# A change to a kernel

A Trainium2 kernel in raw Bass. Each change is traced through the code before it is run; then its result is given, and at the end why.

## The inputs

From the reference program:

~~~python
kernel_name = 'mk_cond_resid_d4_seqx_r4_10edf6'
~~~

The reference program's inputs, by name, type and shape:

~~~text
x: float32 [32, 64, 512]
itok_Bx257_0_4111: int32 [32, 257]
itok_B_37_3939: int32 [32]
itok_B_0_7: int32 [32]
itok_B_0_3: int32 [32]
itok_B_0_6: int32 [32]
L0_cond_Wq: float32 [512, 512]
L0_cond_Wk: float32 [256, 512]
L0_cond_Wv: float32 [256, 512]
L0_cond_Wo: float32 [512, 512]
L0_cond_q_norm_scale: float32 [64]
L0_cond_k_norm_scale: float32 [64]
L0_cond_k_blocks: float32 [4112, 4, 16, 64]
L0_cond_v_blocks: float32 [4112, 4, 16, 64]
L1_cond_weights: float32 [8, 64, 64]
L2_cond_W_base: float32 [512, 512]
L2_cond_Wt: float32 [512, 512]
L2_cond_A: float32 [4, 16, 512]
L2_cond_B_w: float32 [4, 512, 16]
L2_cond_Wp: float32 [512, 512]
L2_cond_scaling: float32 [4]
L3_cond_W: float32 [512, 512]
L3_cond_A: float32 [8, 16, 512]
L3_cond_Bm: float32 [8, 512, 16]
L3_cond_scalings: float32 [8]
~~~

## The kernel

This version passes the check below. Parts that the changes do not touch are left out, as marked.

~~~python
import concourse.bass as bass
from concourse import mybir
from contextlib import ExitStack
import numpy as np
NB, NT, D = 32, 64, 512
G, HD = 4, 64
BLOCK, WINDOW, NSLOT = 16, 256, 257
NPOOL = 16 * NSLOT
TILES = NB // 2
C = D // 128
WS = 21
NW = 5
WX = WS + NW
WK = WS * BLOCK
CH = 3
KP = WK // CH
SP_ = KP // BLOCK
NE2, NE3, RANK = 4, 8, 16
STAGES = 3
WINDOWS = 5
NONE = 1 << 20
NEG = 1.0e30
SHIFT = 271
WIN_COLS = 32 * WS
TABLE_ROWS = NB * NSLOT + WS - WS + 4
_WIDTHS = [[("ident", 128), ("same_batch", 128), ("of3", NE3)],
           [("order", NW * NW * NB), ("off", 1), ("toff", NW * BLOCK), ("code", 1), ("ones", NB)],
           [("inv", 32), ("tpos", 1), ("win", 1)]]
CONST, NCONST = {}, [0, 0, 0]
# ... lines 30 to 35 left out
    def put(name, a):
        k, c, w = CONST[name]
        t[k][:a.shape[0], c:c + w] = a.reshape(a.shape[0], w)
# ... lines 39 to 57 left out
def after(eng, sem, value):
    if value > 0:
        eng.wait_ge(sem, value)
def build(nc, xt, xtok, kvrows, wkv, wq, wo, qs, ks, w1, wbn, wt, a2t, b2t, wpt, s2, w3, a3t, b3t, s3,
          table, kvl, subj, ad2, ad3, const, constf, conste, masks, out):
    f32, i32, f16, f32r = mybir.dt.float32, mybir.dt.int32, mybir.dt.float16, mybir.dt.float32r
    ALU, ACT, AX = mybir.AluOpType, mybir.ActivationFunctionType, mybir.AxisListType.X
    ctx = ExitStack()
    with ctx:
        def sb(name, shape, dt=f32):
            return ctx.enter_context(nc.sbuf_tensor(name, shape, dt))
        def sem(name):
            return ctx.enter_context(nc.semaphore(name))
        newkv = nc.dram_tensor("newkv", [NB * NT + 1, 2 * G * HD], f32).ap()
        newkv_t = newkv[1:NB * NT + 1, :].rearrange("(n p) f -> n p f", p=128)
        utab2 = nc.dram_tensor("utab2", [NE3 * NE2, RANK, 2, 512], f32).ap()
        utab3 = nc.dram_tensor("utab3", [NE3, RANK, 2, 512], f32).ap()
        ttab2 = nc.dram_tensor("ttab2", [NE2, 128, C, 2 * RANK], f32).ap()
        ttab3 = nc.dram_tensor("ttab3", [NE3, 128, C, 2 * RANK], f32).ap()
        wtab = nc.dram_tensor("wtab", [8, NT, NT], f32).ap()
        cst = [sb("cst", [128, NCONST[0]]), sb("cst_few", [NB, NCONST[1]]), sb("cst_first", [128, NCONST[2]])]
        def con(name, rows=128):
            k, c, w = CONST[name]
            return cst[k][0:rows, c:c + w]
        ident = con("ident")
        wq_s = [sb(f"wq_{w}", [128, C, 512], f32r) for w in ("hi", "lo")]
        wo_s = [sb(f"wo_{w}", [128, C, 512], f32r) for w in ("hi", "lo")]
        wf_s = [sb(f"wf_{w}", [128, C, 512], f32r) for w in ("hi", "lo")]
# ... lines 86 to 91 left out
        def part(rows, words, dt=f32):
            v = windows[0:rows, at[0]:at[0] + words]
            at[0] += words
            return v if dt == f32 else v.bitcast(dt)
# ... lines 96 to 132 left out
        qt_s = [sb(f"qt_s{i}", [128, 512]) for i in range(2)]
# ... lines 134 to 136 left out
        w1i = [sb(f"w1i{i}", [128, 128]) for i in range(2)]
# ... lines 138 to 150 left out
        def early(name, shape, dt=f32):
            return early_ctx.enter_context(nc.sbuf_tensor(name, shape, dt))
# ... lines 153 to 164 left out
        x1 = sb("x1", [128, 512])
        usel = [sb(f"usel{i}", [128, 2, 512], f32r) for i in range(2)]
        xo = [sb(f"xo{i}", [128, 512]) for i in range(2)]
        zh, zl = sb("zh", [128, 128], f32r), sb("zl", [128, 128], f32r)
# ... lines 169 to 172 left out
        mask = [sb(f"mask{i}", [128, WK]) for i in range(3)]
        ot_s = [sb(f"ot_{w}", [128, 4, 128], f32r) for w in ("hi", "lo")]
        xtok_s = stage[0]
        x2 = sb("x2", [128, 2, C, 128], f32r)
        x2_s = [x2[:, i] for i in range(2)]
        tsel = [sb(f"tsel{i}", [128, C, 4, 2 * RANK], f32r) for i in range(2)]
        u2p = [[x2[:, i].rearrange("p c t -> p (c t)") for i in range(2)],
               [ot_s[i][:].rearrange("p k t -> p (k t)") for i in range(2)],
               [tsel[i][:].rearrange("p c v r -> p (c v r)") for i in range(2)],
               [u2c[i].bitcast(f32r) for i in range(2)]]
        b3p = [prob[2][:].rearrange("p g k -> p (g k)")[:, 512 * i:512 * i + 512].bitcast(f32r) for i in range(2)]
        banks = ctx.enter_context(nc.psum_tensor("banks", [128, 8, 512], f32))
        bank = [banks[:, i] for i in range(8)]
        sbk = bank[0:4]
        tb = bank[4:6]
        ob = bank[6]
        gb = bank[7]
        names = """l_first l_const l_few l_kvc l_kv l_ad l_scale l_table l_wbn l_w3 l_low l_wt l_wpt l_low3 l_w1tab
            set_dve zeroed row0_stored slot_ready blk_ready blkd_ready blkrow_mm blkrow_ev covered same_ready later_ready
            lose_mm wcode_ready win_mm rows_ready idx_ready tab_ready scale_ready sin_done qtab_ready meta_ready w1_ident
            ka_mm k_sq k_vc k_ss k_ms k_rstd k_t2 k_n k_rot
            wb_ident w3_ident split_hi split_lo up_mm up_ev t2_mm t2_hi t2_ev t3_mm t3_hi t3_ev ct_mm ct_ev u2f_mm u2f_ev
            b3_scaled b3_hi b3_parts b3_stored comb_mm comb_ev u2_hi u2_parts wf_mm wf_hi wf_ev u_stored
            l_xtok xq_hi xq_lo q_mm q_sq q_ss q_ms q_rstd q_t2 q_n q_rot qt_mm qt_ev
            kt_mm kt_ev s_mm negs_ready exp_done rinv_ready norm_done pt_mm pt_ev pv_mm ot_hi ot_lo
            wo_mm x1_ready l1_mm x2_hi x2_lo z_mm z_clear z_hi z_ready out_mm xo_ready""".split()
        S = {n: sem(n) for n in names}
        l_wkv = [sem(f"l_wkv{i}") for i in range(C)]
        l_stage = [sem(f"l_stage{i}") for i in range(STAGES)]
        l_xt = [sem(f"l_xt{i}") for i in range(4)]
        l_mask = [sem(f"l_mask{i}") for i in range(3)]
        l_w1 = [sem(f"l_w1{i}") for i in range(2)]
        l_tsel = [sem(f"l_tsel{i}") for i in range(2)]
        l_usel = [sem(f"l_usel{i}") for i in range(2)]
        kv_stored = [sem(f"kv_stored{i}") for i in range(2)]
        stored = [sem(f"stored{i}") for i in range(2)]
        kv_in = [sem(f"kv_in{i}") for i in range(WINDOWS)]
        block = ctx.enter_context(nc.Block())
        splits = [(w[0][:, c], w[1][:, c], src[:, c]) for w, src in ((wq_s, wq), (wo_s, wo)) for c in range(C)]
        PAIRS = TILES // 2
        HW = WX * NB // 2
        HR = WIN_COLS // 2
        def x_count(t):
            return 1 if t == 0 else 4 + t // 4 + (1 if t % 4 else 0)
        def table_half(eng, w, a):
            lo, hi = (nscale[w][:, 32 * h:32 * h + 32].unsqueeze(1).to_broadcast([128, TILES, 32]) for h in (0, 1))
            if a == 0:
                eng.tensor_tensor(costab[w][:, :, 0:32], cosx[:], lo, ALU.mult)
                return eng.tensor_tensor(costab[w][:, :, 32:64], cosx[:], hi, ALU.mult)
            eng.tensor_tensor(sintab[w][:, :, 32:64], sinx[:], lo, ALU.mult)
            return eng.tensor_tensor(sintab[w][:, :, 0:32], nsinx[:], hi, ALU.mult)
        def qb(t):
            return gb if t == 0 else sbk[3]
        def kpair(i):
            return banks[:, 2 * (i % 3):2 * (i % 3) + 2]
        @block.sync
        def _(sp):
            sp.dma_start(wkv_s[:, 0], wkv[:, 0]).then_inc(l_wkv[0], 16)
            sp.dma_start(xt_s[0][:], xt[0]).then_inc(l_xt[0], 16)
            for c in range(1, C):
                sp.dma_start(wkv_s[:, c], wkv[:, c]).then_inc(l_wkv[c], 16)
            for i in range(1, 4):
                sp.dma_start(xt_s[i][:], xt[i]).then_inc(l_xt[i], 16)
            for w, src in (("q", qs), ("k", ks)):
                sp.dma_start(nscale[w][:], src.partition_broadcast(128)).then_inc(S["l_scale"], 16)
            def load_split(k):
                after(sp, S["split_lo"], k - STAGES + 1)
                sp.dma_start(stage[k % STAGES][:], splits[k][2]).then_inc(l_stage[k % STAGES], 16)
            def load_keys_x(i):
                for n in (2 * i + 4, 2 * i + 5):
                    sp.wait_ge(S["ka_mm"], n - 3)
                    if n == 4:
                        sp.wait_ge(S["xq_lo"], 1)
                    sp.dma_start(xt_s[n % 4][:], xt[n]).then_inc(l_xt[n % 4], 16)
            def store_pair(i):
                sp.wait_ge(S["k_rot"], i + 1)
                sp.wait_ge(S["k_vc"], i + 1)
                for a in range(2):
                    sp.dma_start(newkv_t[2 * i + a], kvo[i % 2][:, a]).then_inc(kv_stored[i % 2], 16)
            def load_rows(dst, src, name):
                for c in range(C):
                    sp.dma_start(dst[:, c], src[:, c]).then_inc(S[name], 16)
            def spread_rows():
                sp.wait_ge(S["rows_ready"], 1)
                for s in range(SP_):
                    sp.dma_start(idx_all[BLOCK * s:BLOCK * s + BLOCK].rearrange("p (k c) b -> p k c b", k=2),
                                 rows.rearrange("p k (c s b) -> p k c s b", c=CH, s=SP_)[:, :, :, s, :]).then_inc(S["idx_ready"], 16)
# ... lines 260 to 288 left out
            def load_x(t):
                if t < 4:
                    sp.wait_ge(S["ka_mm"], TILES)
                else:
                    sp.wait_ge(S["xq_lo"], t - 3)
                sp.dma_start(xt_s[t % 4][:], xt[t]).then_inc(l_xt[t % 4], 16)
            def load_mask(b):
                after(sp, S["negs_ready"], 4 * (b - 2))
                o = sp.value_load(offi[0:1, b:b + 1], min_val=0, max_val=SHIFT)
                sp.dma_start(mask[b % 3][:], masks[:, bass.ds(o, WK)]).then_inc(l_mask[b % 3], 16)
            def load_tile(t):
                i = t % 2
                after(sp, S["l1_mm"], t - 1)
                for u in range(2):
                    s = sp.value_load(subj_s[0:1, 2 * t + u:2 * t + u + 1], min_val=0, max_val=7)
                    h = slice(64 * u, 64 * u + 64)
                    sp.dma_start(w1i[i][h, h], wtab[bass.ds(s, 1)].rearrange("a c n -> (a c) n")).then_inc(l_w1[i], 16)
                after(sp, S["out_mm"], t - 1)
                if t == 0:
                    sp.wait_ge(S["wf_mm"], C)
                for u in range(2):
# ... lines 310 to 315 left out
                    for l, tab, a in ((0, utab2, a23), (1, utab3, a3)):
                        sp.dma_start(usel[i][64 * u + 32 * l:64 * u + 32 * l + 32].bitcast(f32),
                                     tab[bass.ds(a, 1)].to_broadcast([2, RANK, 2, 512])).then_inc(l_usel[i], 16)
            def store_out(t):
                sp.wait_ge(S["xo_ready"], t + 1)
                sp.dma_start(out[t], xo[t % 2][:]).then_inc(stored[t % 2], 16)
            sp.wait_ge(S["meta_ready"], 2)
            load_x(1)
# ... lines 324 to 341 left out
            def store_tables():
                for j in range(NE3 // 2):
                    sp.wait_ge(S["u2_parts"], j + 1)
                    for v in range(2):
                        sp.dma_start(utab2[8 * j:8 * j + 8, :, v], u2p[j][v].bitcast(f32)).then_inc(S["u_stored"], 16)
                sp.wait_ge(S["u_stored"], 16 * 11)
                sp.wait_ge(S["b3_stored"], 32)
            for k in range(NB):
                t = k // 2
                if k >= 1 and k + 2 < NB:
                    load_mask(k + 2)
                if k == 1:
                    store_tables()
                    load_tile(0)
                if k % 2 == 0:
                    if t >= 2:
                        store_out(t - 2)
                    if k:
                        load_tile(t)
                    if t + 4 < TILES:
                        load_x(t + 4)
                    after(sp, S["x1_ready"], t)
                    sp.dma_start(xtok_s[:], xtok[t]).then_inc(S["l_xtok"], 16)
            store_out(TILES - 2)
            store_out(TILES - 1)
            for i in range(2):
                sp.wait_ge(stored[i], 8 * TILES)
        @block.gpsimd
        def _(pool):
            P = nc.gpsimd
            P.memset(half[:], -0.5)
            P.memset(qt_s[1][:], 0.0)
            for i in range(2):
                P.memset(w1i[i][:], 0.0)
            P.memset(psum_p[0][:], 0.0).then_inc(S["zeroed"], 1)
            pool.wait_ge(S["zeroed"], 1)
            P.dma_start(newkv[0:1, :], qt_s[1][127:128]).then_inc(S["row0_stored"], 16)
            pool.wait_ge(S["slot_ready"], 1)
            for i in range(2):
                P.indirect_dma_start(blk_i[i][:], None, table, bass.IndirectOffsetOnAxis(ap=slots[:, i:i + 1], axis=0),
                                     bounds_check=NB * NSLOT + 3, oob_is_err=False).then_inc(S["l_table"], 16)
            pool.wait_ge(S["l_table"], 32)
            P.tensor_copy(blk[:, 0:WS], blk_i[0][:])
            P.tensor_copy(blk[:, WS:WX], blk_i[1][:, 0:NW]).then_inc(S["blk_ready"], 1)
            pool.wait_ge(S["blk_ready"], 1)
            pool.wait_ge(S["l_const"], 16)
            P.tensor_tensor(blkd.rearrange("p (s b) -> p s b", b=NB), blk[:].unsqueeze(2).to_broadcast([NB, WX, NB]),
                            con("ident", NB)[:, 0:NB].unsqueeze(1).to_broadcast([NB, WX, NB]), ALU.mult).then_inc(S["blkd_ready"], 1)
            def root(w, value, i):
                pool.wait_ge(S[w + "_ms"], value)
                P.tensor_tensor(rstd[i][:], ms[:], half[:], ALU.pow).then_inc(S[w + "_rstd"], 1)
            def split_low(k):
                pool.wait_ge(S["split_hi"], k + 1)
                P.tensor_tensor(splits[k][1], stage[k % STAGES][:], splits[k][0].bitcast(f32), ALU.subtract).then_inc(S["split_lo"], 1)
# ... lines 396 to 401 left out
            root("k", 3, 0)
            pool.wait_ge(S["blkrow_ev"], 2)
            for j in range(NW - 2, NW):
                last = P.tensor_scalar(same[:, j, :], blkrow, blk[:, WS + j:WS + j + 1], None, ALU.is_equal)
            last.then_inc(S["same_ready"], 1)
            split_low(0)
            root("k", 4, 0)
# ... lines 409 to 413 left out
            def gather(b, new):
                i = b % WINDOWS
                if new:
                    pool.wait_ge(kv_in[i], 96 * (b // WINDOWS) + 48)
                for c in range(CH):
                    P.indirect_dma_start(
                        kv_s[i][:, c, :], None, newkv if new else kvrows,
                        bass.IndirectOffsetOnAxis(ap=idx_all[:, new * CH + c, b:b + 1], axis=0),
                        bounds_check=NB * NT if new else NPOOL * BLOCK - 1, oob_is_err=False,
                    ).then_inc(kv_in[i], 16)
# ... lines 424 to 428 left out
            gather(1, 0)
            pool.wait_ge(S["row0_stored"], 16)
            for i in range(2):
                pool.wait_ge(kv_stored[i], 32 * (PAIRS // 2))
# ... lines 433 to 437 left out
            def root_query(t):
                root("q", t + 1, 1)
            for k in range(NB):
# ... lines 441 to 447 left out
                if k + 4 < NB:
                    pool.wait_ge(S["pv_mm"], k)
                    gather(k + 4, 0)
                if k % 2 == 0 and k // 2 + 1 < TILES:
                    root_query(k // 2 + 1)
        @block.scalar
        def _(act):
            A = nc.scalar
# ... lines 456 to 460 left out
            def xq_high(t):
                act.wait_ge(l_xt[t % 4], 16 * x_count(t))
                after(act, S["q_mm"], t)
                A.activation(xq_s[0][:], xt_s[t % 4][:], ACT.Copy).then_inc(S["xq_hi"], 1)
# ... lines 465 to 469 left out
            def key_pair(i):
                act.wait_ge(S["ka_mm"], 2 * i + 2)
                after(act, S["k_ss"], i)
                A.activation(sq[:].rearrange("p (a g) d -> p a g d", a=2),
                             kpair(i)[:, :, 0:256].rearrange("p a (g d) -> p a g d", g=G), ACT.Square).then_inc(S["k_sq"], 1)
                after(act, kv_stored[i % 2], 32 * (i // 2))
                A.activation(kvo[i % 2][:, :, 256:512], kpair(i)[:, :, 256:512], ACT.Copy).then_inc(S["k_vc"], 1)
            def split_high(k):
                act.wait_ge(l_stage[k % STAGES], 16 * (k // STAGES + 1))
                A.activation(splits[k][0], stage[k % STAGES][:], ACT.Copy).then_inc(S["split_hi"], 1)
            def evac(dst, src, ready, done, value=1):
                act.wait_ge(S[ready], value)
                A.activation(dst, src, ACT.Copy).then_inc(S[done], 1)
# ... lines 483 to 510 left out
            def keys_ev(b):
                for p in range(2):
                    act.wait_ge(S["kt_mm"], 2 * b + p + 1)
                    after(act, S["s_mm"], 4 * (b - 2) + 2 * p + 2)
                    A.activation(kt_s[b % 2][p][:], sbk[p][:, 0:WK], ACT.Copy).then_inc(S["kt_ev"], 1)
            def exps(b, g):
                act.wait_ge(S["negs_ready"], 4 * b + g + 1)
                after(act, S["norm_done"], 4 * (b - 2) + g + 1)
                pr = prob[b % 3][:, g, :]
                A.activation(pr, pr, ACT.Exp, bias=negmax[:, g:g + 1], scale=-1.0,
                             accum_out=psum_p[b % 2][:, g:g + 1]).then_inc(S["exp_done"], 1)
            def probs_ev(b, g):
                act.wait_ge(S["pt_mm"], 4 * b + g + 1)
                after(act, S["pv_mm"], b)
                A.activation(pt_s[g][:], tb[g % 2][0:KP, 0:CH * 128].rearrange("p (c q) -> p c q", c=CH),
                             ACT.Copy).then_inc(S["pt_ev"], 1)
            def attn_high(t):
                act.wait_ge(S["pv_mm"], 2 * t + 2)
                after(act, S["wo_mm"], t)
                if t == 0:
                    act.wait_ge(S["u_stored"], 16 * 11)
                A.activation(ot_s[0][:].rearrange("p k (u t) -> p u k t", u=2), ob[:].rearrange("p (u k t) -> p u k t", u=2, k=4),
                             ACT.Copy).then_inc(S["ot_hi"], 1)
            def query_square(t):
                act.wait_ge(S["q_mm"], t + 1)
                after(act, S["q_ss"], t)
                if t == 1:
                    act.wait_ge(S["k_ss"], PAIRS)
                A.activation(sq[:], qb(t)[:].rearrange("p (h d) -> p h d", h=8), ACT.Square).then_inc(S["q_sq"], 1)
            def queries_ev(t):
                act.wait_ge(S["qt_mm"], t + 1)
                after(act, S["s_mm"], 8 * (t - 1))
                A.activation(qt_s[t % 2][:], sbk[2][:], ACT.Copy).then_inc(S["qt_ev"], 1)
            def mixed_high(t):
                act.wait_ge(S["l1_mm"], t + 1)
                after(act, S["out_mm"], t)
                if t == 0:
                    act.wait_ge(S["u_stored"], 16 * 11)
                A.activation(x2_s[0], gb[:].rearrange("p (c t) -> p c t", c=C), ACT.Copy).then_inc(S["x2_hi"], 1)
            def out_ev(t):
                act.wait_ge(S["out_mm"], t + 1)
                after(act, stored[t % 2], 16 * (t // 2))
                A.activation(xo[t % 2][:], gb[:], ACT.Copy).then_inc(S["xo_ready"], 1)
            def fold_high(k):
                act.wait_ge(S["wf_mm"], k + 1)
                A.activation(wf_s[0][:, k], (gb if k else ob)[:], ACT.Copy).then_inc(S["wf_hi"], 1)
            queries_ev(0)
            evac(t3tab[:, :, :, 0].rearrange("p e c r -> p c e r"), tb[1][:].rearrange("p (c e r) -> p c e r", c=C, e=NE3), "t3_mm", "t3_hi")
            evac(ct[:], tb[0][:, 0:64], "ct_mm", "ct_ev")
            keys_ev(0)
            act.wait_ge(S["u2f_mm"], 1)
            A.activation(u2f, gb[:], ACT.Copy, scale=s2_s[:]).then_inc(S["u2f_ev"], 1)
            for g in range(G):
                exps(0, g)
# ... lines 565 to 592 left out
                        mixed_high(t - 1)
                    else:
                        fold_high(2)
                    if t + 1 < TILES:
                        queries_ev(t + 1)
                    if n < NB:
                        keys_ev(n)
                    probs_ev(k, 0)
                    probs_ev(k, 1)
                    if t == 0:
                        fold_high(3)
                    if t + 2 < TILES:
                        xq_high(t + 2)
                    probs_ev(k, 2)
                    probs_ev(k, 3)
                    if n < NB:
                        for g in range(G):
                            exps(n, g)
            attn_high(TILES - 1)
            out_ev(TILES - 2)
            mixed_high(TILES - 1)
            out_ev(TILES - 1)
        @block.vector
        def _(dve):
            V = nc.vector
            n_set = [0]
            def link(ins):
                n_set[0] += 1
                ins.then_inc(S["set_dve"], 1)
                dve.wait_ge(S["set_dve"], n_set[0])
            dve.wait_ge(S["l_kvc"], 16)
            link(V.tensor_scalar(kvc[:, 1:2], kvc[:, 0:1], 4, None, ALU.arith_shift_right))
            V.tensor_copy(kvcf[:, 1:2], kvc[:, 0:1])
            link(V.tensor_copy(kvcf[:, 0:1], kvc[:, 1:2]))
            link(V.tensor_scalar(kvcf[:, 2:3], kvcf[:, 0:1], -16.0, 0.0, ALU.add, ALU.max))
            dve.wait_ge(S["l_first"], 16)
            V.tensor_tensor(kvcf[:, 3:4], kvcf[:, 2:3], con("win", NB), ALU.add)
            link(V.tensor_tensor(kvcf[:, 4:5], kvcf[:, 0:1], con("win", NB), ALU.add))
            V.tensor_copy(slots[:], kvcf[:, 3:5]).then_inc(S["slot_ready"], 1)
            link(V.scalar_tensor_tensor(kvcf[:, 5:6], kvcf[:, 0:1], -16.0, kvcf[:, 1:2], ALU.mult, ALU.add))
            dve.wait_ge(S["l_kv"], 16)
# ... lines 634 to 641 left out
            MAGIC = 1.5 * 2.0 ** 23
# ... lines 643 to 651 left out
            link(V.scalar_tensor_tensor(turns[:], rest[:], -1.0, rest[:], ALU.mult, ALU.max))
            V.tensor_scalar(turns[:], turns[:], -1.0, float(np.pi / 2), ALU.mult, ALU.add).then_inc(S["tab_ready"], 1)
            dve.wait_ge(S["l_few"], 16)
            link(V.tensor_scalar(wt_tok[:], con("toff", NB), kvcf[:, 5:6], None, ALU.subtract))
            link(V.tensor_scalar(wt_ge[:], wt_tok[:], 0.0, None, ALU.is_ge))
            link(V.scalar_tensor_tensor(cover[:], wt_tok[:], float(NT), wt_ge[:], ALU.is_lt, ALU.mult))
            V.scalar_tensor_tensor(code[:], wt_tok[:], con("code", NB), cover[:], ALU.add, ALU.mult).then_inc(S["covered"], 1)
            dve.wait_ge(S["l_scale"], 32)
            V.tensor_scalar(nscale["q"][:], nscale["q"][:], 1.0, None, ALU.add)
            V.tensor_scalar(nscale["k"][:], nscale["k"][:], 1.0, None, ALU.add).then_inc(S["scale_ready"], 1)
            dve.wait_ge(S["scale_ready"], 1)
            dve.wait_ge(S["sin_done"], 1)
# ... lines 664 to 667 left out
            def key_pair(i):
                dve.wait_ge(S["k_sq"], i + 1)
                V.reduce_sum(ss[:], sq[:], AX).then_inc(S["k_ss"], 1)
                dve.wait_ge(S["k_ss"], i + 1)
                V.tensor_scalar(ms[:], ss[:], 1.0 / HD, 1e-6, ALU.mult, ALU.add).then_inc(S["k_ms"], 1)
                dve.wait_ge(S["k_vc"], i + 1)
                after(dve, S["k_rot"], i)
# ... lines 675 to 680 left out
                dve.wait_ge(S["k_t2"], i + 1)
                V.tensor_tensor(t1[:], t1[:], t2[:], ALU.add).then_inc(S["k_n"], 1)
                dve.wait_ge(S["k_rstd"], i + 1)
                dve.wait_ge(S["k_n"], i + 1)
# ... lines 685 to 689 left out
            def index_first():
                dve.wait_ge(S["blkrow_ev"], 2)
                for j in range(NW - 2):
                    last = V.tensor_scalar(same[:, j, :], blkrow, blk[:, WS + j:WS + j + 1], None, ALU.is_equal)
                link(last)
            def index_later():
                dve.wait_ge(S["same_ready"], 1)
                V.tensor_tensor(later, same[:, :, WIN_COLS:], con("order", NB).rearrange("p (j e) -> p j e", j=NW),
                                ALU.mult).then_inc(S["later_ready"], 1)
            def index_code():
                dve.wait_ge(S["lose_mm"], 1)
                V.scalar_tensor_tensor(wcode[:], bank[6][0:NB, 0:NW * BLOCK], 0.0, code[:], ALU.is_equal, ALU.mult).then_inc(S["wcode_ready"], 1)
            def index_rows():
                dve.wait_ge(S["win_mm"], 1)
                for i in range(2):
                    h = slice(HR * i, HR * i + HR)
                    w = bank[6 + i][0:BLOCK, 0:HR]
                    has = (qrot, qt_s[0])[i][0:BLOCK, 0:HR]
                    V.tensor_scalar(none[:, h], w, 0.0, float(NONE), ALU.is_equal, ALU.mult)
                    link(V.tensor_scalar(has, w, 0.0, float(NONE), ALU.is_gt, ALU.mult))
                    V.tensor_tensor(rows[:, 1, h], w, none[:, h], ALU.add)
                    link(V.scalar_tensor_tensor(has, blkrow[0:BLOCK, h], float(BLOCK), has, ALU.mult, ALU.add))
                    last = V.tensor_scalar(rows[:, 0, h], has, con("off", BLOCK), None, ALU.add)
                last.then_inc(S["rows_ready"], 1)
            def meta():
                link(V.tensor_scalar(w0f[:], k0f[:], -16.0, 0.0, ALU.add, ALU.max))
                link(V.scalar_tensor_tensor(w0f[:], w0f[:], 16.0, kvf[:], ALU.mult, ALU.subtract))
                V.tensor_scalar(offi[:], w0f[:], float(SHIFT), None, ALU.add).then_inc(S["meta_ready"], 1)
                dve.wait_ge(S["l_ad"], 16 * 5)
                V.tensor_copy(adf[:, 0, :], ad2_s[:])
                link(V.tensor_copy(adf[:, 1, :], ad3_s[:]))
                link(V.scalar_tensor_tensor(adf[:, 2, :], adf[:, 1, :], float(NE2), adf[:, 0, :], ALU.mult, ALU.add))
                V.tensor_copy(pair_s[:], adf[:, 2, :]).then_inc(S["meta_ready"], 1)
                dve.wait_ge(S["l_w1tab"], 16)
                V.tensor_tensor(w1tab[:], w1tab[:], con("ident", NT)[:, 0:NT].unsqueeze(1).to_broadcast([NT, 8, 64]), ALU.add).then_inc(S["w1_ident"], 1)
# ... lines 725 to 736 left out
            def low(hi, dst, src, ready, value, done):
                dve.wait_ge(S[ready], value)
                V.tensor_tensor(dst, src, hi.bitcast(f32), ALU.subtract).then_inc(S[done], 1)
            def split_low(k):
                dve.wait_ge(S["split_lo"], k)
                low(splits[k][0], splits[k][1], stage[k % STAGES][:], "split_hi", k + 1, "split_lo")
            def query_first(t):
                dve.wait_ge(S["q_sq"], t + 1)
                dve.wait_ge(S["k_rot"], min(7 + t, PAIRS))
                after(dve, S["q_rot"], t)
                src = qb(t)[:].rearrange("p (h d) -> p h d", h=8)
                cos, sin = (x["q"][:, t:t + 1, :] for x in (costab, sintab))
                V.tensor_tensor(t1[:], src, cos.to_broadcast([128, 8, 64]), ALU.mult)
                V.tensor_tensor(t2[:, :, 0:32], src[:, :, 32:64], sin[:, :, 0:32].to_broadcast([128, 8, 32]), ALU.mult)
                V.tensor_tensor(t2[:, :, 32:64], src[:, :, 0:32], sin[:, :, 32:64].to_broadcast([128, 8, 32]), ALU.mult).then_inc(S["q_t2"], 1)
            def query_sums(t):
                V.reduce_sum(ss[:], sq[:], AX).then_inc(S["q_ss"], 1)
                dve.wait_ge(S["q_ss"], t + 1)
                V.tensor_scalar(ms[:], ss[:], 1.0 / HD, 1e-6, ALU.mult, ALU.add).then_inc(S["q_ms"], 1)
                dve.wait_ge(S["q_t2"], t + 1)
                V.tensor_tensor(t1[:], t1[:], t2[:], ALU.add).then_inc(S["q_n"], 1)
            def query_last(t):
                after(dve, S["qt_mm"], t)
                dve.wait_ge(S["q_rstd"], t + 1)
                dve.wait_ge(S["q_n"], t + 1)
                V.tensor_tensor(qrot[:].rearrange("p (h d) -> p h d", h=8), t1[:],
                                rstd[1][:].unsqueeze(2).to_broadcast([128, 8, 64]), ALU.mult).then_inc(S["q_rot"], 1)
# ... lines 764 to 778 left out
            def b3_split():
                dve.wait_ge(S["b3_scaled"], 1)
                V.tensor_copy(b3p[0], b3_s[:]).then_inc(S["b3_hi"], 1)
                dve.wait_ge(S["b3_hi"], 1)
                V.tensor_tensor(b3p[1], b3_s[:], b3p[0].bitcast(f32), ALU.subtract).then_inc(S["b3_parts"], 1)
            def combined_low(j):
                if j == 3:
                    dve.wait_ge(S["u2_parts"], 2)
                low(u2p[j][0], u2p[j][1], u2c[j], "u2_hi", j + 1, "u2_parts")
            def xq_low(t):
                low(xq_s[0][:], xq_s[1][:], xt_s[t % 4][:], "xq_hi", t + 1, "xq_lo")
# ... lines 790 to 802 left out
            def soft(b, g):
                dve.wait_ge(l_mask[b % 3], 16 * (b // 3 + 1))
                if b == 2 and g == 0:
                    dve.wait_ge(S["b3_stored"], 32)
                dve.wait_ge(S["s_mm"], 4 * b + g + 1)
                after(dve, S["exp_done"], 4 * (b - 1) + g + 1)
                after(dve, S["pt_mm"], 4 * (b - 3) + g + 1)
                V.tensor_tensor_reduce(out=prob[b % 3][:, g, :], in0=sbk[g][:, 0:WK], in1=mask[b % 3][:],
                                       scale=-1.0 / 16, scalar=3.0e38, op0=ALU.add, op1=ALU.min,
                                       accum_out=negmax[:, g:g + 1]).then_inc(S["negs_ready"], 1)
            def scale(b, p):
                dve.wait_ge(S["exp_done"], 4 * b + 2 * p + 2)
                V.reciprocal(rinv[b % 2][:, 2 * p:2 * p + 2], psum_p[b % 2][:, 2 * p:2 * p + 2]).then_inc(S["rinv_ready"], 1)
                dve.wait_ge(S["rinv_ready"], 2 * b + p + 1)
                for g in (2 * p, 2 * p + 1):
                    pr = prob[b % 3][:, g, :]
                    V.tensor_scalar(pr, pr, rinv[b % 2][:, g:g + 1], None, ALU.mult).then_inc(S["norm_done"], 1)
            def attn_low(t):
                low(ot_s[0][:].rearrange("p k (u t) -> p u k t", u=2), ot_s[1][:].rearrange("p k (u t) -> p u k t", u=2),
                    ob[:].rearrange("p (u k t) -> p u k t", u=2, k=4), "ot_hi", t + 1, "ot_lo")
            def residual(t):
                dve.wait_ge(S["wo_mm"], t + 1)
                dve.wait_ge(S["l_xtok"], 16 * (t + 1))
                V.tensor_tensor(x1[:], gb[:], xtok_s[:], ALU.add).then_inc(S["x1_ready"], 1)
            def mixed_low(t):
                low(x2_s[0], x2_s[1], gb[:].rearrange("p (c t) -> p c t", c=C), "x2_hi", t + 1, "x2_lo")
            def ranks(t):
                dve.wait_ge(S["z_mm"], t + 1)
                z = sbk[3][0:64, 0:256].rearrange("p (u a t) -> p u a t", u=2, a=2)
                own = [slice(64 * u, 64 * u + 64) for u in range(2)]
                if t >= 1:
                    dve.wait_ge(S["out_mm"], t)
                for u in range(2):
                    V.tensor_copy(zh[own[u], own[u]], z[:, u, 0])
                    last = V.reduce_sum(zsum[own[u], 0:64], z[:, u].rearrange("p a t -> p t a"), AX)
                last.then_inc(S["z_hi"], 1)
                dve.wait_ge(S["z_hi"], t + 1)
                for u in range(2):
                    last = V.tensor_tensor(zl[own[u], own[u]], zsum[own[u], 0:64], zh[own[u], own[u]].bitcast(f32), ALU.subtract)
                last.then_inc(S["z_ready"], 1)
            def ranks_clear():
                dve.wait_ge(S["wf_mm"], C)
                for half in (zh, zl):
                    for u in range(2):
                        h, o = slice(64 * u, 64 * u + 64), slice(64 - 64 * u, 128 - 64 * u)
                        last = V.tensor_scalar(half[h, o], con("same_batch")[h, o], 0.0, None, ALU.mult)
                last.then_inc(S["z_clear"], 1)
            def fold_low(k):
                low(wf_s[0][:, k], wf_s[1][:, k], (gb if k else ob)[:], "wf_hi", k + 1, "wf_ev")
            def combine(j):
                dve.wait_ge(S["comb_mm"], j + 1)
                dve.wait_ge(S["u2f_ev"], 1)
                V.scalar_tensor_tensor(u2c[j], tb[j % 2][:], s2_s[:], u2f, ALU.mult, ALU.add).then_inc(S["comb_ev"], 1)
            b3_split()
            for g in range(G):
# ... lines 858 to 888 left out
                        fold_low(1)
                    for g in range(G):
                        soft(n, g)
                    if t + 1 < TILES:
                        query_last(t + 1)
                else:
                    if t == 0:
                        fold_low(2)
                        fold_low(3)
                    if t + 2 < TILES:
                        xq_low(t + 2)
                    if t >= 1:
                        ranks(t - 1)
                    if n < NB:
                        for g in range(G):
                            soft(n, g)
                    if k == 1:
                        ranks_clear()
            attn_low(TILES - 1)
            residual(TILES - 1)
            mixed_low(TILES - 1)
            ranks(TILES - 1)
        @block.tensor
        def _(pe):
            mm = nc.tensor.matmul
            def dense(to, lhs, rhs):
                for c in range(C):
                    last = mm(to, lhs(c), rhs(c), start=(c == 0), stop=(c == C - 1))
                return last
            def dense3(to, lhs, rhs, more=False):
                for c in range(C):
                    for a, b in ((0, 0), (0, 1), (1, 0)):
                        last = mm(to, lhs(a, c), rhs(b, c), start=(c == 0 and a == b), stop=(c == C - 1 and a == 1 and not more))
                return last
            def key_tile(n):
                i = n // 2
                pe.wait_ge(l_xt[n % 4], 16 * (n // 4 + 1))
                if n % 2 == 0:
                    after(pe, S["k_vc"], i - 2)
                    after(pe, S["k_t2"], i - 2)
                to = kpair(i)[:, n % 2]
                for c in range(C):
                    if n == 0:
                        pe.wait_ge(l_wkv[c], 16)
                    last = mm(to, xt_s[n % 4][:, c, :], wkv_s[:, c, :], start=(c == 0), stop=(c == C - 1))
                last.then_inc(S["ka_mm"], 1)
            def queries(t):
                pe.wait_ge(S["xq_lo"], t + 1)
                after(pe, S["negs_ready"], 8 * t - 4)
                dense3(qb(t)[:], lambda p, c: xq_s[p][:, c, :], lambda p, c: wq_s[p][:, c, :]).then_inc(S["q_mm"], 1)
            def queries_t(t):
                pe.wait_ge(S["q_rot"], t + 1)
                after(pe, S["negs_ready"], 8 * t - 1)
                o = sbk[2][:].rearrange("p (a v q t) -> p a q v t", a=2, v=2, q=2)
                for k in range(4):
                    last = nc.tensor.transpose(o[:, k // 2, k % 2], qrot[:, 128 * k:128 * k + 128], ident)
                last.then_inc(S["qt_mm"], 1)
            def index_blocks():
                pe.wait_ge(S["blkd_ready"], 1)
                pe.wait_ge(S["l_few"], 16)
                for i in range(2):
                    last = mm(bank[6 + i][0:NB, 0:HW], con("ones", NB), blkd[:, HW * i:HW * i + HW], start=True, stop=True)
                last.then_inc(S["blkrow_mm"], 1)
            def index_lose():
                pe.wait_ge(S["later_ready"], 1)
                pe.wait_ge(S["covered"], 1)
                for j in range(NW):
                    for k in range(NW):
                        last = mm(bank[6][0:NB, BLOCK * j:BLOCK * j + BLOCK], later[:, k, NB * j:NB * j + NB],
                                  cover[:, BLOCK * k:BLOCK * k + BLOCK], start=(k == 0), stop=(k == NW - 1))
                last.then_inc(S["lose_mm"], 1)
            def index_win():
                pe.wait_ge(S["wcode_ready"], 1)
                for i in range(2):
                    for j in range(NW):
                        last = mm(bank[6 + i][0:BLOCK, 0:HR], wcode[:, BLOCK * j:BLOCK * j + BLOCK], same[:, j, HR * i:HR * i + HR],
                                  start=(j == 0), stop=(j == NW - 1))
                last.then_inc(S["win_mm"], 1)
            for n in range(6):
                key_tile(n)
            index_blocks()
            for n in range(6, 10):
                key_tile(n)
            index_lose()
            for n in range(10, 12):
                key_tile(n)
            index_win()
            for n in range(12, 14):
                key_tile(n)
            pe.wait_ge(S["rows_ready"], 1)
            pe.wait_ge(S["split_lo"], C)
            queries(0)
            for n in range(14, TILES):
                key_tile(n)
            def turned(to, w, r, n):
                for k in range(C):
                    last = dense(to[:, n * k:n * k + n], lambda c: w[:, c, 128 * k:128 * k + 128], lambda c: r[:, c, :])
                return last
# ... lines 987 to 1003 left out
            pe.wait_ge(S["w3_ident"], 1)
            dense(gb[:], lambda c: upt[:, c].rearrange("p e r -> p (e r)"), lambda c: w3_s[:, c, :]).then_inc(S["u2f_mm"], 1)
            def combined(j):
                pe.wait_ge(S["ct_ev"], 2)
                pe.wait_ge(S["b3_scaled"], 1)
                pe.wait_ge(S["t3_ev"], 1)
                after(pe, S["comb_ev"], j - 1)
                mm(tb[j % 2][:], ctm[:, 2 * j:2 * j + 2, :], b3_s[:], start=True, stop=True).then_inc(S["comb_mm"], 1)
            def fold(k):
                after(pe, S["wf_ev"], k)
                if k == 1:
                    pe.wait_ge(S["u2f_ev"], 1)
                dense((gb if k else ob)[:], lambda c: wbn_s[:, c, 128 * k:128 * k + 128], lambda c: w3_s[:, c, :]).then_inc(S["wf_mm"], 1)
            def keys_t(b):
                pe.wait_ge(kv_in[b % WINDOWS], 96 * (b // WINDOWS + 1))
                after(pe, S["negs_ready"], 4 * b)
                for p in range(2):
                    for c in range(CH):
                        last = nc.tensor.transpose(sbk[p][:, KP * c:KP * c + KP], kv_s[b % WINDOWS][:, c, 128 * p:128 * p + 128],
                                                   ident[0:KP, 0:KP])
                    last.then_inc(S["kt_mm"], 1)
            def scores(b):
# ... lines 1026 to 1032 left out
                for g in range(G):
# ... lines 1034 to 1037 left out
                    cols = slice(256 * p + 128 * u, 256 * p + 128 * u + 128)
                    mm(sbk[g][:, 0:WK], qt_s[t % 2][r, cols], kt_s[b % 2][p][r, :], start=True, stop=True).then_inc(S["s_mm"], 1)
            def probs_t(b, g):
                pe.wait_ge(S["norm_done"], 4 * b + g + 1)
                after(pe, S["pt_ev"], 4 * b + g - 1)
                for c in range(CH):
                    last = nc.tensor.transpose(tb[g % 2][0:KP, 128 * c:128 * c + 128], prob[b % 3][:, g, KP * c:KP * c + KP], ident)
                last.then_inc(S["pt_mm"], 1)
            def values(b):
                t, u = b // 2, b % 2
                after(pe, S["ot_lo"], t)
                for p in range(2):
                    pe.wait_ge(S["pt_ev"], 4 * b + 2 * p + 2)
                    for c in range(CH):
                        for h in range(2):
                            g = 2 * p + h
                            col = 256 * u + 128 * p
                            last = mm(ob[64 * h:64 * h + 64, col:col + 128], kv_s[b % WINDOWS][:, c, 256 + 64 * g:320 + 64 * g],
                                      pt_s[g][:, c, :], start=(c == 0), stop=(c == CH - 1))
                last.then_inc(S["pv_mm"], 1)
            def project(t):
                pe.wait_ge(S["ot_lo"], t + 1)
                if t == 0:
                    pe.wait_ge(S["wf_ev"], C)
                after(pe, S["xo_ready"], t)
                dense3(gb[:], lambda p, c: ot_s[p][:, c, :], lambda p, c: wo_s[p][:, c, :]).then_inc(S["wo_mm"], 1)
            def mix(t):
                pe.wait_ge(S["x1_ready"], t + 1)
                pe.wait_ge(l_w1[t % 2], 32 * (t // 2 + 1))
                for c in range(C):
                    last = mm(gb[:, 128 * c:128 * c + 128], x1[:, 128 * c:128 * c + 128], w1i[t % 2][:], start=True, stop=True)
                last.then_inc(S["l1_mm"], 1)
            def base(t):
                pe.wait_ge(S["x2_lo"], t + 1)
                dense3(gb[:], lambda p, c: x2_s[p][:, c, :], lambda p, c: wf_s[p][:, c, :], more=True)
            def ranks(t, b):
                pe.wait_ge(l_tsel[t % 2], 64 * (t // 2 + 1))
                pe.wait_ge(S["x2_lo"], t + 1)
                pe.wait_ge(S["negs_ready"], 4 * b + 4)
                for u in range(2):
                    for c in range(C):
                        last = mm(sbk[3][0:64, 128 * u:128 * u + 128].rearrange("p (a t) -> p a t", a=2),
                                  tsel[t % 2][:, c, 2 * u:2 * u + 2].rearrange("p v r -> p (v r)"), x2[:, :, c, 64 * u:64 * u + 64],
                                  start=(c == 0), stop=(c == C - 1))
                last.then_inc(S["z_mm"], 1)
            def up(t):
                pe.wait_ge(S["z_ready"], t + 1)
                pe.wait_ge(S["z_clear"], 1)
                pe.wait_ge(l_usel[t % 2], 64 * (t // 2 + 1))
                for a, b in ((0, 0), (0, 1), (1, 0)):
                    last = mm(gb[:], (zh, zl)[a][:], usel[t % 2][:, b], start=False, stop=(a == 1))
                last.then_inc(S["out_mm"], 1)
            keys_t(0)
            scores(0)
# ... lines 1092 to 1120 left out
                    if t + 1 < TILES:
                        queries_t(t + 1)
                    if n < NB:
                        keys_t(n)
                    probs_t(k, 0)
                    probs_t(k, 1)
                    if t >= 1:
                        base(t - 1)
                        ranks(t - 1, k)
                    else:
                        fold(3)
                    probs_t(k, 2)
                    probs_t(k, 3)
                    if n < NB:
                        scores(n)
                    values(k)
                    if t >= 1:
                        up(t - 1)
            end = TILES - 1
            project(end)
            mix(end)
            base(end)
            ranks(end, NB - 1)
            up(end)
def kernel(x, itok_Bx257_0_4111, itok_B_37_3939, itok_B_0_7, itok_B_0_3, itok_B_0_6,
           L0_cond_Wq, L0_cond_Wk, L0_cond_Wv, L0_cond_Wo, L0_cond_q_norm_scale, L0_cond_k_norm_scale,
           L0_cond_k_blocks, L0_cond_v_blocks, L1_cond_weights, L2_cond_W_base, L2_cond_Wt, L2_cond_A,
           L2_cond_B_w, L2_cond_Wp, L2_cond_scaling, L3_cond_W, L3_cond_A, L3_cond_Bm, L3_cond_scalings):
    import concourse.bacc as bacc
    from concourse.bass_utils import run_bass_kernel_spmd
    def chunks(a):
        a = np.asarray(a)
        return np.ascontiguousarray(a.reshape(-1, 128, a.shape[1]).transpose(1, 0, 2))
    x = np.asarray(x)
    xf = x.reshape(TILES, 128, D)
    wq = np.asarray(L0_cond_Wq).T.reshape(D, 2, 2, 2, HD)
    wo = np.asarray(L0_cond_Wo).T.reshape(2, 2, 2, HD, D)
    rows = np.concatenate([np.asarray(a).transpose(0, 2, 1, 3).reshape(NPOOL * BLOCK, G * HD)
                           for a in (L0_cond_k_blocks, L0_cond_v_blocks)], axis=1)
    const, constf, conste, masks = constants()
    arrays = dict(
        xt=np.ascontiguousarray(xf.reshape(TILES, 128, C, 128).transpose(0, 3, 2, 1)),
        xtok=np.ascontiguousarray(xf),
        kvrows=rows,
        wkv=chunks(np.concatenate([np.asarray(L0_cond_Wk), np.asarray(L0_cond_Wv)], axis=0).T),
        wq=chunks(wq.transpose(0, 1, 3, 2, 4).reshape(D, 512)),
        wo=chunks(wo.transpose(0, 2, 1, 3, 4).reshape(512, D)),
        qs=np.asarray(L0_cond_q_norm_scale), ks=np.asarray(L0_cond_k_norm_scale),
        w1=np.asarray(L1_cond_weights),
        wbn=chunks(np.asarray(L2_cond_W_base)),
        wt=chunks(L2_cond_Wt),
        a2t=chunks(np.asarray(L2_cond_A).reshape(NE2 * RANK, D).T),
        b2t=chunks(np.asarray(L2_cond_B_w).transpose(1, 0, 2).reshape(D, NE2 * RANK)),
        wpt=chunks(np.asarray(L2_cond_Wp).T),
        s2=np.tile(np.repeat(np.asarray(L2_cond_scaling), RANK), 2)[:, None],
        w3=chunks(np.asarray(L3_cond_W).T),
        a3t=chunks(np.asarray(L3_cond_A).reshape(NE3 * RANK, D).T),
        b3t=np.ascontiguousarray(np.asarray(L3_cond_Bm).transpose(0, 2, 1).reshape(NE3 * RANK, D)),
        s3=np.repeat(np.asarray(L3_cond_scalings), RANK)[:, None],
        table=np.lib.stride_tricks.sliding_window_view(
            np.concatenate([np.asarray(itok_Bx257_0_4111).reshape(-1), np.zeros(WS + 3, np.int32)]), WS),
        kvl=np.asarray(itok_B_37_3939), subj=np.asarray(itok_B_0_7),
        ad2=np.asarray(itok_B_0_3), ad3=np.asarray(itok_B_0_6),
        const=const, constf=constf, conste=conste, masks=masks,
    )
    arrays = {n: np.ascontiguousarray(a) for n, a in arrays.items()}
    nc = bacc.Bacc("TRN2", target_bir_lowering=False, num_devices=1)
    args = {n: nc.dram_tensor(n + "_dram", a.shape, mybir.dt.from_np(a.dtype), kind="ExternalInput").ap()
            for n, a in arrays.items()}
    out = nc.dram_tensor("out_dram", (TILES, 128, D), mybir.dt.float32, kind="ExternalOutput").ap()
    build(nc, out=out, **args)
    r = run_bass_kernel_spmd(nc, [{n + "_dram": a for n, a in arrays.items()}], core_ids=[0])
    return r.results[0]["out_dram"].reshape(NB, NT, D)
~~~

## The check

Each version is built for the chip and then run in the instruction-level simulator with its race detector on. The run must end, and the outputs must be finite and agree with the reference within bounds. A version can fail by a data race, a semaphore race, a deadlock, NaN or inf, wrong values, a read of memory that it has not written, or a refusal by the build. The simulator fills memory that was never written with NaN and refuses most reads of bytes that still belong to an earlier tile.

## Change 1, to the kernel above

~~~diff
--- before.py
+++ after.py
@@ -188,7 +188,7 @@
         ob = bank[6]
         gb = bank[7]
         names = """l_first l_const l_few l_kvc l_kv l_ad l_scale l_table l_wbn l_w3 l_low l_wt l_wpt l_low3 l_w1tab
-            set_dve zeroed row0_stored slot_ready blk_ready blkd_ready blkrow_mm blkrow_ev covered same_ready later_ready
+            set_dve still zeroed row0_stored slot_ready blk_ready blkd_ready blkrow_mm blkrow_ev covered same_ready later_ready
             lose_mm wcode_ready win_mm rows_ready idx_ready tab_ready scale_ready sin_done qtab_ready meta_ready w1_ident
             ka_mm k_sq k_vc k_ss k_ms k_rstd k_t2 k_n k_rot
             wb_ident w3_ident split_hi split_lo up_mm up_ev t2_mm t2_hi t2_ev t3_mm t3_hi t3_ev ct_mm ct_ev u2f_mm u2f_ev
@@ -223,6 +223,17 @@
             return eng.tensor_tensor(sintab[w][:, :, 0:32], nsinx[:], hi, ALU.mult)
         def qb(t):
             return gb if t == 0 else sbk[3]
+        end = TILES - 1
+        def end_attn(h):
+            return ob[:].rearrange("p (u k t) -> p u k t", u=2, k=4)[:, :, 2 * h:2 * h + 2]
+        def end_project(h):
+            return (sbk[0], sbk[3])[h][:, 0:256]
+        def end_out(h):
+            return (sbk[2], ob)[h][:, 0:256]
+        def end_tokens(o, h):
+            return o[:, 2 * h:2 * h + 2].rearrange("p k (u t) -> p u k t", u=2)
+        def end_mixed(h):
+            return (sbk[1], tb[1])[h][:, 0:256].rearrange("p (c t) -> p c t", c=2)
         def kpair(i):
             return banks[:, 2 * (i % 3):2 * (i % 3) + 2]
         @block.sync
@@ -363,14 +374,16 @@
                     after(sp, S["x1_ready"], t)
                     sp.dma_start(xtok_s[:], xtok[t]).then_inc(S["l_xtok"], 16)
             store_out(TILES - 2)
-            store_out(TILES - 1)
+            for h in range(2):
+                sp.wait_ge(S["xo_ready"], TILES + h)
+                sp.dma_start(out[TILES - 1][:, 256 * h:256 * h + 256], xo[1][:, 256 * h:256 * h + 256]).then_inc(stored[1], 16)
             for i in range(2):
-                sp.wait_ge(stored[i], 8 * TILES)
+                sp.wait_ge(stored[i], 8 * TILES + 16 * i)
         @block.gpsimd
         def _(pool):
             P = nc.gpsimd
+            P.memset(qt_s[1][:], 0.0).then_inc(S["still"], 1)
             P.memset(half[:], -0.5)
-            P.memset(qt_s[1][:], 0.0)
             for i in range(2):
                 P.memset(w1i[i][:], 0.0)
             P.memset(psum_p[0][:], 0.0).then_inc(S["zeroed"], 1)
@@ -608,10 +621,19 @@
                     if n < NB:
                         for g in range(G):
                             exps(n, g)
-            attn_high(TILES - 1)
-            out_ev(TILES - 2)
-            mixed_high(TILES - 1)
-            out_ev(TILES - 1)
+            act.wait_ge(S["pv_mm"], NB)
+            act.wait_ge(S["wo_mm"], end)
+            A.activation(ot_s[0][:].rearrange("p k (u t) -> p u k t", u=2), ob[:].rearrange("p (u k t) -> p u k t", u=2, k=4),
+                         ACT.Copy).then_inc(S["ot_hi"], 1)
+            out_ev(end - 1)
+            for h in range(2):
+                act.wait_ge(S["l1_mm"], TILES + h)
+                act.wait_ge(S["out_mm"], end)
+                A.activation(x2_s[0][:, 2 * h:2 * h + 2], end_mixed(h), ACT.Copy).then_inc(S["x2_hi"], 1)
+            for h in range(2):
+                act.wait_ge(S["out_mm"], TILES + h)
+                after(act, stored[1], 16 * (end // 2))
+                A.activation(xo[1][:, 256 * h:256 * h + 256], end_out(h), ACT.Copy).then_inc(S["xo_ready"], 1)
         @block.vector
         def _(dve):
             V = nc.vector
@@ -904,10 +926,16 @@
                             soft(n, g)
                     if k == 1:
                         ranks_clear()
-            attn_low(TILES - 1)
-            residual(TILES - 1)
-            mixed_low(TILES - 1)
-            ranks(TILES - 1)
+            for h in range(2):
+                low(end_tokens(ot_s[0], h), end_tokens(ot_s[1], h), end_attn(h), "ot_hi", TILES, "ot_lo")
+            for h in range(2):
+                dve.wait_ge(S["wo_mm"], TILES + h)
+                dve.wait_ge(S["l_xtok"], 16 * TILES)
+                cols = slice(256 * h, 256 * h + 256)
+                V.tensor_tensor(x1[:, cols], end_project(h), xtok_s[:, cols], ALU.add).then_inc(S["x1_ready"], 1)
+            for h in range(2):
+                low(x2_s[0][:, 2 * h:2 * h + 2], x2_s[1][:, 2 * h:2 * h + 2], end_mixed(h), "x2_hi", TILES + h, "x2_lo")
+            ranks(end)
         @block.tensor
         def _(pe):
             mm = nc.tensor.matmul
@@ -964,6 +992,11 @@
                         last = mm(bank[6 + i][0:BLOCK, 0:HR], wcode[:, BLOCK * j:BLOCK * j + BLOCK], same[:, j, HR * i:HR * i + HR],
                                   start=(j == 0), stop=(j == NW - 1))
                 last.then_inc(S["win_mm"], 1)
+            def run_in():
+                pe.wait_ge(S["still"], 1)
+                for n in range(2):
+                    mm(gb[:], qt_s[1][:, 0:128], qt_s[1][:], start=True, stop=True)
+            run_in()
             for n in range(6):
                 key_tile(n)
             index_blocks()
@@ -1136,12 +1169,44 @@
                     values(k)
                     if t >= 1:
                         up(t - 1)
-            end = TILES - 1
-            project(end)
-            mix(end)
-            base(end)
+            def project_end():
+                pe.wait_ge(S["negs_ready"], 4 * NB)
+                for h in range(2):
+                    cols = slice(256 * h, 256 * h + 256)
+                    for c in range(C):
+                        pe.wait_ge(S["ot_lo"], TILES + c // 2)
+                        for a, b in ((0, 0), (0, 1), (1, 0)):
+                            last = mm(end_project(h), ot_s[a][:, c, :], wo_s[b][:, c, cols], start=(c == 0 and a == b), stop=(c == C - 1 and a == 1))
+                    last.then_inc(S["wo_mm"], 1)
+            def mix_end():
+                pe.wait_ge(l_w1[end % 2], 32 * (end // 2 + 1))
+                pe.wait_ge(S["pt_ev"], 4 * NB)
+                for h in range(2):
+                    pe.wait_ge(S["x1_ready"], TILES + h)
+                    for c in (2 * h, 2 * h + 1):
+                        last = mm(end_mixed(h)[:, c % 2], x1[:, 128 * c:128 * c + 128], w1i[end % 2][:], start=True, stop=True)
+                    last.then_inc(S["l1_mm"], 1)
+            def base_end(h):
+                pe.wait_ge(S["x2_lo"], TILES + h)
+                for v in range(2):
+                    for c in (2 * h, 2 * h + 1):
+                        for a, b in ((0, 0), (0, 1), (1, 0)):
+                            mm(end_out(v), x2_s[a][:, c, :], wf_s[b][:, c, 256 * v:256 * v + 256], start=(c == 0 and a == b), stop=False)
+            def up_end():
+                pe.wait_ge(S["z_ready"], TILES)
+                pe.wait_ge(l_usel[end % 2], 64 * (end // 2 + 1))
+                for h in range(2):
+                    cols = slice(256 * h, 256 * h + 256)
+                    for a, b in ((0, 0), (0, 1), (1, 0)):
+                        last = mm(end_out(h), (zh, zl)[a][:], usel[end % 2][:, b, cols], start=False, stop=(a == 1))
+                    last.then_inc(S["out_mm"], 1)
+            project_end()
+            mix_end()
+            base_end(0)
+            pe.wait_ge(S["x2_lo"], TILES + 1)
             ranks(end, NB - 1)
-            up(end)
+            base_end(1)
+            up_end()
 def kernel(x, itok_Bx257_0_4111, itok_B_37_3939, itok_B_0_7, itok_B_0_3, itok_B_0_6,
            L0_cond_Wq, L0_cond_Wk, L0_cond_Wv, L0_cond_Wo, L0_cond_q_norm_scale, L0_cond_k_norm_scale,
            L0_cond_k_blocks, L0_cond_v_blocks, L1_cond_weights, L2_cond_W_base, L2_cond_Wt, L2_cond_A,
~~~

### Trace

1. The diff, hunk by hunk.
- New semaphore `still`.
- New views, `end` = 15: `end_attn` (halves of `ob`, bank 6), `end_project` (banks 0, 3), `end_out` (banks 2, 6), `end_tokens`, `end_mixed` (banks 1, 5).
- Sync: last store split in two column halves on `stored[1]`; final waits 128 and 144.
- GpSimd: the `qt_s[1]` memset moves first and increments `still`.
- Scalar tail: one `ot_hi` copy, `out_ev(14)`, two `x2_hi` copies, two `xo[1]` copies.
- Vector tail: halves of `ot_lo`, `x1_ready`, `x2_lo`, then `ranks(15)`.
- Tensor head: `run_in`, two matmuls from `qt_s[1]` into `gb` (bank 7).
- Tensor tail: `project_end`, `mix_end`, `base_end`, `up_end`.

2. Legality of `run_in`. `mm(gb[:], qt_s[1][:, 0:128], qt_s[1][:], start=True, stop=True)` has fp32 SBUF operands, 128 stationary columns and 512 fp32 output columns, one bank. The memset writes all of `qt_s[1]`, and `pe.wait_ge(S["still"], 1)` orders the read behind it. The next printed writer of bank 7 is `index_blocks`, a matmul; the Trainium skill, "PSUM — Partial Sum Buffer", states that matmuls start and complete in program order. Scalar and Vector reads of bank 7 follow later Tensor increments.

3. Who writes `qt_s[1]` next? `queries_ev(1)` waits `qt_mm` ≥ 2, an increment on a Tensor instruction issued after `run_in`. `index_rows` uses `qt_s[0]`, a different tile. The read by `run_in` is over before the overwrite.

4. The zero row. `P.dma_start(newkv[0:1, :], qt_s[1][127:128])` waits only `zeroed` ≥ 1, carried by the `psum_p[0]` memset. Does that cover the moved memset? It preceded the incrementing memset on the same queue before and still does, now one place earlier. The Trainium skill, "GPSIMD Engine Reference", warns that cores are not ordered against each other, but completion needs all eight cores, and each core works through its queue in order. Completion of the last memset therefore follows each core's share of the first.

5. Counts for tile 15. Through tile 14, `ot_hi`, `ot_lo`, `wo_mm`, `x1_ready`, `l1_mm`, `x2_hi`, `x2_lo`, `out_mm`, `xo_ready` each reach 15. Then `ot_hi` gets one increment (16) and the others two (16, 17). `z_mm` and `z_ready` reach 16. Every wait `TILES + h` is 16 or 17 and is reachable. Each of these semaphores has one incrementing engine.

6. Stores. `stored[0]` takes tiles 0, 2, …, 14: 8 × 16 = 128. `stored[1]` takes tiles 1, …, 13 (112) plus two halves, 144 = 128 + 16. The Scalar wait `16 * (end // 2)` = 112 comes before the first `xo[1]` write. The halves need `xo_ready` 16 and 17, so neither exists at the first wait. At h = 1 the wait repeats with 112, already met, while half 0 may be in flight; it writes columns 256:512, and that store reads 0:256. The final wait is the full count of both stores, so no partial value is relied on.

7. `project_end`, banks 0 and 3. Last readers: `soft(31, 0)` and `soft(31, 3)`, covered by `negs_ready` ≥ 128. `keys_ev(31)` reads banks 0 and 1 before `probs_ev(31, 3)` on Scalar, which feeds `pv_mm` 32, `ot_hi` 16, `ot_lo` 16. Does Vector `ranks(14)` still read `z` in bank 3 when h = 1 writes it? The `z` reads finish before `z_hi`, and `up(14)` waits `z_ready` ≥ 15 on Tensor ahead of `project_end`. That wait closes it.

8. Dropped waits of `project(15)`. `after(pe, S["xo_ready"], t)` protected `gb`, which `out_ev(14)` reads. The new tail writes banks 0, 3, 1, 5, 2, 6 and never bank 7, so the wait has nothing left to guard. `wf_ev` applied to t = 0 only. `z_clear` ≥ 1 was met in `up(0)`.

9. `ot_s` halves. `end_tokens(o, h)` is [p, u, 2, 64] over k = 2h, 2h+1, matching `end_attn(h)`. Chunk c waits `ot_lo` ≥ 16 + c // 2, so c = 0, 1 need half 0 and c = 2, 3 need half 1. Both lows wait `ot_hi` ≥ 16, so Scalar's read of bank 6 has ended before Vector's. Scalar's waits `pv_mm` 32 and `wo_mm` 15 equal those of `attn_high(15)`.

10. Residual. Vector reads bank 0 after `wo_mm` 16 while Tensor writes bank 3, a different bank; bank 3 is read after 17. `x1` was last read by `mix(14)`, earlier on Tensor than the `wo_mm` 16 increment. `l_xtok` 256 equals the old `16 * (t + 1)`.

11. `mix_end`, banks 1 and 5. Bank 5 is `tb[1]`, last read by `probs_ev(31, 3)`; `pt_ev` ≥ 128 covers it. Bank 1 was read by `soft(31, 1)`, under `negs_ready` 128. Each matmul is its own group with `start=True`; the second clears bits, not data. `l_w1[1]` 256 is unchanged. Scalar reads bank 1 after `l1_mm` 16 and bank 5 after 17; Vector follows on `x2_hi` 16 and 17. Scalar's second copy on bank 5 overlaps Vector on bank 1 only. `out_mm` ≥ 15 protects `x2` from `base(14)` and `ranks(14)`.

12. `base_end(0)`, banks 2 and 6. Bank 6 readers: Vector lows, done by `ot_lo` 17, waited at c = 2 of `project_end`. Bank 2 readers: `soft(31, 2)` under `negs_ready` 128, and `queries_ev(15)` earlier on Scalar. `start` is set once per bank at c = 0, a = b = 0; pair (0, 0) is the only one with a == b. `base_end(0)` reads `x2` chunks 0, 1 while Vector writes chunks 2, 3: disjoint bytes.

13. `ranks(15)` between the two halves. It waits `x2_lo` 17 and starts a group in bank 3 while groups in banks 2 and 6 stay open; the zero region is one bank, so they are untouched. Is the residual's read of bank 3 over? `mix_end` waited `x1_ready` 17. Vector then reads bank 3 while `base_end(1)` writes banks 2 and 6.

14. `up_end`. `usel[1][:, b, cols]` is [128, 256], accumulated with `start=False` onto set bits. Scalar reads bank 2 after `out_mm` 16 while Tensor writes bank 6, and bank 6 after 17. The columns 256h agree across `wf_s`, `usel`, `xo[1]` and `out`.

15. Cycles. Scalar's `out_ev(14)` needs `out_mm` 15 and `stored[0]` 112, both from earlier work; no tail wait points forward. The loop bodies between the printed ranges are left out, as are parts of `load_tile` and `scores`.

16. Weighing. No printed access lacks an ordering, all counts match, and the accumulation groups sit in separate banks. The riskiest new access is the write of bank 3 in `project_end`, closed by `pe.wait_ge(S["negs_ready"], 4 * NB)` and the `z_ready` wait in `up(14)`; next is bank 6 in `base_end(0)`, closed by `ot_lo` 17. The version is forecast to pass.

Verdict before the run: it passes the check (chance of passing: 80 in 100).

### Result

The version passed the check.

## Why change 1 passed

A near version failed with a data race:

~~~text
PsumBankConflict: PSUM bank conflict (core 0): DVE READ(banks) and the earlier Activation READ(banks) both use PSUM bank 6, partitions 0-31, and nothing orders them: the earlier instruction is Activation instruction #467 and engine DVE is only synchronized with Activation instructions through #466.
Prior Instruction I-4598 : ACT Activation out=[dt.float32r@ot_hi_set+256:[[512, 128], [64, 2], [128, 2], [1, 64]]] in=[dt.float32@banks_set+3200:[[4096, 128], [256, 2], [1, 128]], 0, 1, 0] func=ActivationFunctionType.Copy  update:S[ot_hi]++1
[cut]
~~~

From that version to this one (the hunks that bear on the fault; 4 others are left out):

~~~diff
--- before.py
+++ after.py
@@ -620,6 +624,6 @@
             act.wait_ge(S["pv_mm"], NB)
             act.wait_ge(S["wo_mm"], end)
-            for h in range(2):
-                A.activation(end_tokens(ot_s[0], h), end_attn(h), ACT.Copy).then_inc(S["ot_hi"], 1)
+            A.activation(ot_s[0][:].rearrange("p k (u t) -> p u k t", u=2), ob[:].rearrange("p (u k t) -> p u k t", u=2, k=4),
+                         ACT.Copy).then_inc(S["ot_hi"], 1)
             out_ev(end - 1)
             for h in range(2):
@@ -924,10 +928,10 @@
                         ranks_clear()
             for h in range(2):
-                low(end_tokens(ot_s[0], h), end_tokens(ot_s[1], h), end_attn(h), "ot_hi", TILES + h, "ot_lo")
+                low(end_tokens(ot_s[0], h), end_tokens(ot_s[1], h), end_attn(h), "ot_hi", TILES, "ot_lo")
             for h in range(2):
                 dve.wait_ge(S["wo_mm"], TILES + h)
                 dve.wait_ge(S["l_xtok"], 16 * TILES)
                 cols = slice(256 * h, 256 * h + 256)
-                V.tensor_tensor(x1[:, cols], sbk[0][:, cols], xtok_s[:, cols], ALU.add).then_inc(S["x1_ready"], 1)
+                V.tensor_tensor(x1[:, cols], end_project(h), xtok_s[:, cols], ALU.add).then_inc(S["x1_ready"], 1)
             for h in range(2):
                 low(x2_s[0][:, 2 * h:2 * h + 2], x2_s[1][:, 2 * h:2 * h + 2], end_mixed(h), "x2_hi", TILES + h, "x2_lo")
~~~

The place where the near version broke was bank 6 (`ob`) at tile 15, read by both ScalarE and VectorE. The deciding rule comes from the Trainium skill, "PSUM — Partial Sum Buffer": two engines on one bank × quadrant collide, read against read included, even on disjoint columns. The message enforces the same rule.

The near version split the Scalar copy into two, raising `ot_hi` to 16 and then 17, while the Vector lows waited `"ot_hi", TILES + h`. The instruction I-4598 reads `banks_set+3200`, which is 6 × 512 + 128, and writes `ot_hi_set+256`, so it is the h = 1 copy. DVE was synchronized only through #466, one short of #467. The DVE instruction is not printed; it is the h = 0 `low`, released at 16, since the h = 1 `low` and every later Vector instruction stand behind the wait for 17, which I-4598 raises. It reads columns 0:128 and 256:384, while the copy reads 128:256 and 384:512: different bytes, same bank.

This version copies all of `ob[:]` in one activation with one increment, and both lows wait `"ot_hi", TILES`. Value 16 now means ScalarE has left bank 6. The original `attn_high` and `attn_low` were protected the same way, by a whole-bank copy and the wait `t + 1`. Behaviour on a chip: not run.

The trace in hindsight. Step 9 decided it: both lows wait `ot_hi` 16 behind one whole-bank copy.

Step 7's "Last readers: `soft(31, 0)` and `soft(31, 3)`" is false for bank 3: Vector `ranks(14)` reads it later, since Tensor `ranks(14, 31)` first waits `negs_ready` 4 × 31 + 4 = 128. The same step then covers that read with `z_ready` 15, the wait that closes bank 3; the `negs_ready` wait named in step 16 is already met there. Step 16 did not rank the Scalar and Vector reads of bank 6.

Steps 3, 5, 7 and 12 rested partly on left-out loop lines. The pass settles, for the simulator, the repeated `stored[1]` 112 wait and the open groups in banks 2 and 6.

To carry over. When a PSUM evacuation is split into column halves to pipeline two engines, check ordering per bank and quadrant, not per byte: any two accesses by the two engines to one bank and quadrant must be ordered, here by having the second engine wait for the first engine's copy of the whole bank, or the halves must lie in different banks.
